# A change to a kernel

A Trainium2 kernel in Tile for eight cores. Each change is traced through the code before it is run; then its result is given, and at the end why.

## The inputs

From the reference program:

~~~python
kernel_name = 'mk_adaln_ffn_d1_seqx_r8_3f3190'
~~~

The reference program's inputs, by name, type and shape, before any split over the cores:

~~~text
x: bfloat16 [8, 256, 128]
cond_8: bfloat16 [8, 8]
L0_cond_skill_gate: bfloat16 [8, 128, 512]
L0_cond_skill_up: bfloat16 [8, 128, 512]
L0_cond_skill_down: bfloat16 [8, 512, 128]
L0_cond_shared_gate: bfloat16 [128, 512]
L0_cond_shared_up: bfloat16 [128, 512]
L0_cond_shared_down: bfloat16 [512, 128]
L0_ffn_shared_w1: bfloat16 [256, 128]
L0_ffn_shared_w2: bfloat16 [128, 256]
L0_ffn_expert_w1: bfloat16 [8, 256, 128]
L0_ffn_expert_w2: bfloat16 [8, 128, 256]
L0_ffn_router_w: bfloat16 [8, 128]
L0_ffn_ln_gamma: bfloat16 [128]
L0_ffn_ln_beta: bfloat16 [128]
~~~

## The kernel

This version passes the check below.

~~~python
from concourse import bass, mybir
from concourse.libnrt import ArmIdentity
from concourse.masks import make_identity
from concourse.kernels.custom_comms.operand import get_peer_info
BF = mybir.dt.bfloat16
F32 = mybir.dt.float32
U32 = mybir.dt.uint32
ACT = mybir.ActivationFunctionType
ALU = mybir.AluOpType
AX = mybir.AxisListType
ENG = mybir.EngineType
CORES = ("core_a", "core_b", "hbm")
def input_shard_spec():
    return {
        "x": (CORES, None, None),
        "cond_8": (CORES, None),
        "L0_ffn_expert_w1": (CORES, None, None),
        "L0_ffn_expert_w2": (CORES, None, None),
        "L0_ffn_shared_w1": (CORES, None),
        "L0_ffn_shared_w2": (CORES, None),
    }
def kernel(tc, ins, outs):
    nc = tc.nc
    ins = {k: v[:] for k, v in ins.items()}
    out = outs[0][:]
    PE, V, S, G, SP = nc.tensor, nc.vector, nc.scalar, nc.gpsimd, nc.sync
    skill = [ins["L0_cond_skill_" + n] for n in ("gate", "up", "down")]
    shared = [ins["L0_cond_shared_" + n] for n in ("gate", "up", "down")]
    arms = {}
    for k in range(128):
        a = ArmIdentity(k, n=128)
        arms[a.logical] = a
    gstage = [nc.dram_tensor(f"gstage{t}", [8, 128, 128], BF) for t in range(2)]
    with (
        tc.sbuf_pool(name="c", bufs=1) as cp,
        tc.sbuf_pool(name="w", bufs=4) as wp,
        tc.psum_pool(name="ps", bufs=2) as ps,
        tc.psum_pool(name="pa", bufs=1) as pa,
    ):
        wall = cp.tile([128, 8, 512], BF, name="wall")
        wall2 = cp.tile([128, 8, 64], BF, name="wall2")
        wloc = cp.tile([128, 512], BF, name="wloc")
        wloc2 = cp.tile([128, 64], BF, name="wloc2")
        osb = [cp.tile([128, 128], BF, name=f"osb{t}") for t in range(2)]
        lg = cp.tile([128, 8], BF, name="lg")
        x_sb = cp.tile([128, 256], BF, name="x_sb")
        raw = cp.tile([128, 768], BF, name="raw")
        mw = [[cp.tile([128, 512], BF, name=f"m{m}{n}") for n in "gud"] for m in range(3)]
        rw = cp.tile([8, 128], BF, name="rw")
        gam = cp.tile([128, 128], BF, name="gam")
        bet = cp.tile([1, 128], BF, name="bet")
        one = cp.tile([1, 128], BF, name="one")
        sm = cp.tile([128, 4], F32, name="sm")
        ident = cp.tile([128, 128], BF, name="ident")
        ident2 = cp.tile([128, 128], BF, name="ident2")
        iota = cp.tile([128, 8], U32, name="iota")
        mhalf = cp.tile([128, 1], F32, name="mhalf")
        warm = cp.tile([128, 1], F32, name="warm")
        wz = cp.tile([128, 512], BF, name="wz")
        cn = cp.tile([128, 4], F32, name="cn")
        sel = cp.tile([128, 2, 2, 128], BF, name="sel")
        with tc.manual_schedule(engines={ENG.PE, ENG.DVE, ENG.Activation, ENG.Pool, ENG.SP}):
            make_identity(nc, ident[:])
            G.dma_start(out=raw[0:32, 512:640], in_=ins["L0_ffn_shared_w1"])
            G.dma_start(out=raw[32:48, 512:768], in_=ins["L0_ffn_shared_w2"])
            SP.dma_start(out=lg[:], in_=ins["cond_8"].broadcast_to([128, 8]))
            SP.dma_start(out=x_sb[:], in_=ins["x"][0].rearrange("(p t) d -> p (t d)", t=2))
            SP.dma_start(out=raw[:, 0:256], in_=ins["L0_ffn_expert_w1"][0].rearrange("(p j) d -> p (j d)", j=2))
            SP.dma_start(out=mw[2][0][:], in_=shared[0])
            SP.dma_start(out=raw[:, 256:512], in_=ins["L0_ffn_expert_w2"][0])
            SP.dma_start(out=mw[2][1][:], in_=shared[1])
            V.memset(warm[:], 0.0)
            V.memset(wz[:].bitcast(U32), 0)
            V.memset(raw[0:32, 640:768], 0.0)
            V.memset(cn[:, 0:2], 0.5 / 128)
            V.memset(cn[:, 2:4], 0.5 / 256)
            V.memset(cn[0:32, 3:4], 0.5 / 128)
            V.memset(sm[:], 0.0)
            V.memset(one[:], 1.0)
            V.memset(sel[:].bitcast(U32), 0)
            cctx = tc.collective(
                replica_groups=[list(range(8))], shared_outs=[wall[:], wall2[:], gstage[0][:], gstage[1][:]], sems=4
            )
            with cctx as cc:
                s_w, s_w2, s_o = cc.sems[0], cc.sems[1], cc.sems[2:]
                S.activation(warm[:], warm[:], ACT.Gelu_apprx_tanh)
                mx = cp.tile([128, 8], BF, name="mx")
                ix = cp.tile([128, 8], U32, name="ix")
                df = cp.tile([128, 1], F32, name="df")
                th = cp.tile([128, 1], F32, name="th")
                wt = cp.tile([128, 2], F32, name="wt")
                V.max(out=mx[:], in_=lg[:])
                V.max_index(out=ix[:], in_max=mx[:], in_values=lg[:])
                V.tensor_tensor(out=df[:], in0=mx[:, 0:1], in1=mx[:, 1:2], op=ALU.subtract)
                def skill_src(n, v):
                    src = skill[n][bass.ds(v, 1)]
                    return (
                        src.rearrange("o h i -> (o h) i") if n < 2
                        else src.rearrange("o (p c) h -> (o p) (c h)", c=4)
                    )
                for e, eng in ((0, SP), (1, G)):
                    v = eng.value_load(ix[0:1, e : e + 1], min_val=0, max_val=7)
                    for n in range(3):
                        if e == 0 and n == 2:
                            SP.dma_start(out=rw[:], in_=ins["L0_ffn_router_w"])
                            SP.dma_start(out=mw[2][2][:], in_=shared[2].rearrange("(p c) h -> p (c h)", c=4))
                        eng.dma_start(out=mw[e][n][:], in_=skill_src(n, v))
                SP.dma_start(out=gam[:], in_=ins["L0_ffn_ln_gamma"].unsqueeze(0).broadcast_to([128, 128]))
                SP.dma_start(out=bet[:], in_=ins["L0_ffn_ln_beta"].unsqueeze(0))
                G.iota(iota[:], [[1, 8]], base=0, channel_multiplier=0)
                G.memset(mhalf[:], -0.5)
                wps = pa.tile([128, 512], F32, name="wps", tag="f")
                def spin(n, cols=512):
                    for _ in range(n):
                        PE.matmul(wps[:, :cols], lhsT=wz[:, 0:128], rhs=wz[:, :cols], start=True, stop=True)
                spin(5)
                xT = cp.tile([128, 256], BF, name="xT")
                xTw = cp.tile([128, 256], BF, name="xTw")
                ptx = pa.tile([128, 2, 128], BF, name="ptx", tag="pt")
                for t in range(2):
                    PE.transpose(ptx[:, t, :], x_sb[:, t * 128 : (t + 1) * 128], ident[:])
                hp = cp.tile([128, 4], F32, name="hp")
                hn = cp.tile([128, 4], F32, name="hn")
                junk = cp.tile([128, 256], BF, name="junk")
                qa = cp.tile([128, 768], BF, name="qa")
                qb = cp.tile([128, 768], BF, name="qb")
                def q_norm(lo, hi=None):
                    c = slice(lo, hi or lo + 1)
                    V.tensor_tensor(out=sm[:, c], in0=sm[:, c], in1=cn[:, c], op=ALU.mult)
                def q_half(lo, hi=None):
                    c = slice(lo, hi or lo + 1)
                    V.tensor_scalar(hp[:, c], sm[:, c], 0.5e-5, None, ALU.max)
                    V.tensor_scalar(hn[:, c], sm[:, c], 0.5e-5, -1.0, ALU.max, ALU.mult)
                def q_scale(lo, hi):
                    q_norm(lo, hi)
                    q_half(lo, hi)
                def q_cmp(i, neg, W=V):
                    lo, hi = ((0, 128), (128, 256), (256, 512), (512, 768))[i]
                    P = 48 if i == 3 else 128
                    q, h, op = ((qa, hp, ALU.is_gt), (qb, hn, ALU.is_lt))[neg]
                    W.tensor_scalar(q[:P, lo:hi], raw[:P, lo:hi], h[:P, i : i + 1], h[:P, i : i + 1], op, ALU.mult)
                def q_mm(out_ap, sl, P=128, r0=0):
                    for k, q in enumerate((qa, qb)):
                        PE.matmul(out_ap, lhsT=q[:P, sl], rhs=ident2[:P, r0:P], start=(k == 0), stop=(k == 1))
                y = [pa.tile([128, 128], F32, name=f"y{t}", tag=f"y{t}") for t in range(2)]
                hids = {}
                gps, ups, gas, ubs = {}, {}, {}, {}
                def mm_g(m, t):
                    gps[m, t] = gp = ps.tile([128, 4, 128], F32, name="gp", tag="g")
                    for c in range(4):
                        PE.matmul(
                            gp[:, c, :], lhsT=mw[m][0][:, c:512:4], rhs=xT[:, t * 128 : (t + 1) * 128], start=True, stop=True
                        )
                def mm_u(m, t):
                    xu = xTw if m == 0 else xT
                    ups[m, t] = up = ps.tile([128, 4, 128], F32, name="up", tag="u")
                    for c in range(4):
                        PE.matmul(
                            up[:, c, :], lhsT=mw[m][1][:, c:512:4], rhs=xu[:, t * 128 : (t + 1) * 128], start=True, stop=True
                        )
                def gelu(m, t):
                    gas[m, t] = ga = wp.tile([128, 512], BF, name="ga")
                    S.activation(ga[:], gps[m, t][:].rearrange("p a b -> p (a b)"), ACT.Gelu_apprx_tanh)
                def ucopy(m, t):
                    ubs[m, t] = ub = wp.tile([128, 512], BF, name="ub", bufs=2)
                    S.copy(ub[:], ups[m, t][:].rearrange("p a b -> p (a b)"))
                def mul(m, t):
                    hids[m, t] = hid = wp.tile([128, 4, 128], BF, name="hid")
                    hv = hid[:].rearrange("p a b -> p (a b)")
                    u = ubs[m, t][:] if (m, t) in ubs else ups[m, t][:].rearrange("p a b -> p (a b)")
                    if m != 1:
                        V.tensor_tensor(out=hv, in0=gas[m, t][:], in1=u, op=ALU.mult)
                    else:
                        V.scalar_tensor_tensor(hv, gas[m, t][:], wt[:, m : m + 1], u, ALU.mult, ALU.mult)
                def down(m, t):
                    for c in range(4):
                        PE.matmul(
                            y[t][:], lhsT=hids[m, t][:, c, :], rhs=mw[m][2][:, c * 128 : (c + 1) * 128],
                            start=(m == 2 and c == 0), stop=(m == 1 and c == 3),
                        )
                V.tensor_scalar(ident2[:], ident[:], 2.0, None, ALU.mult)
                V.tensor_reduce(
                    sm[:, 0:2], raw[:, 0:256].rearrange("p (j d) -> p j d", j=2), AX.X, ALU.add,
                    apply_absolute_value=True,
                )
                S.copy(xT[:].rearrange("d (p t) -> d t p", t=2), ptx[:])
                S.activation(junk[:48, :], raw[:48, 512:768], ACT.Abs, accum_out=sm[:48, 3:4])
                S.activation(junk[:], raw[:, 256:512], ACT.Abs, accum_out=sm[:, 2:3])
                S.activation(th[:], df[:], ACT.Tanh, scale=0.5)
                G.tensor_scalar(wt[:, 0:1], th[:], 0.5, 0.5, ALU.mult, ALU.add)
                G.tensor_scalar(wt[:, 1:2], th[:], -0.5, 0.5, ALU.mult, ALU.add)
                q_norm(0, 2)
                q_half(0, 2)
                q_cmp(0, 0)
                q_cmp(0, 1)
                q_cmp(1, 0)
                q_norm(2, 4)
                q_cmp(1, 1)
                q_half(2, 4)
                q_cmp(2, 0, G)
                mm_g(2, 0)
                gelu(2, 0)
                mm_g(2, 1)
                gelu(2, 1)
                mm_u(2, 0)
                mm_u(2, 1)
                q_cmp(2, 1)
                mul(2, 0)
                mul(2, 1)
                S.activation(xTw[:], xT[:], ACT.Copy, scale=wt[:, 0:1])
                mm_g(0, 0)
                gelu(0, 0)
                pq = pa.tile([128, 4, 128], F32, name="pq", tag="pt")
                for j in range(2):
                    q_mm(pq[:, j, :], slice(j * 128, (j + 1) * 128))
                mm_u(0, 0)
                mm_g(0, 1)
                gelu(0, 1)
                mm_u(0, 1)
                mul(0, 0)
                mm_g(1, 0)
                gelu(1, 0)
                for j in range(2):
                    q_mm(pq[:, 2 + j, :], slice(256 + j, 512, 2))
                S.copy(wloc[:], pq[:].rearrange("p a b -> p (a b)"))
                inc = cc.remote_dma_broadcast_einops(wall[:], wloc[:], remote_sem=s_w, repeat="R p f -> S p R f")
                q_cmp(3, 0, G)
                q_cmp(3, 1, G)
                down(2, 0)
                down(2, 1)
                mul(0, 1)
                mm_g(1, 1)
                gelu(1, 1)
                mm_u(1, 0)
                down(0, 0)
                mul(1, 0)
                mm_u(1, 1)
                down(0, 1)
                mul(1, 1)
                S.activation(warm[:], warm[:], ACT.Silu)
                down(1, 0)
                rwT = cp.tile([128, 8], BF, name="rwT")
                st = cp.tile([128, 2, 6], F32, name="st")
                mv = cp.tile([128, 2, 2], F32, name="mv")
                ve = cp.tile([128, 2], F32, name="ve")
                rs = cp.tile([128, 2], F32, name="rs")
                cen = cp.tile([128, 2, 128], BF, name="cen")
                dg = cp.tile([128, 2, 128], BF, name="dg")
                hT = [cp.tile([128, 128], BF, name=f"hT{t}") for t in range(2)]
                gm = cp.tile([128, 2], F32, name="gm")
                oh = cp.tile([128, 2, 8], U32, name="oh")
                dgt = cp.tile([128, 2, 128], BF, name="dgt")
                def ln_stats(t):
                    V.bn_stats(st[:, t, :], y[t][:])
                    V.bn_aggr(mv[:, t, :], st[:, t, :])
                def ln_pow(t):
                    V.tensor_scalar(ve[:, t : t + 1], mv[:, t, 1:2], 1e-5, None, ALU.add)
                    G.tensor_tensor(out=rs[:, t : t + 1], in0=ve[:, t : t + 1], in1=mhalf[:], op=ALU.pow)
                def ln_cen(t):
                    V.scalar_tensor_tensor(cen[:, t, :], y[t][:], mv[:, t, 0:1], gam[:], ALU.subtract, ALU.mult)
                def ln_diag(t):
                    V.tensor_scalar(dg[:, t, :], ident[:], rs[:, t : t + 1], None, ALU.mult)
                pth = {}
                def ln_beta(t):
                    pth[t] = pa.tile([128, 128], F32, name=f"pth{t}", tag=("pt", "f")[t])
                    PE.matmul(pth[t][:], lhsT=bet[:], rhs=one[:], start=True, stop=False)
                def ln_out(t):
                    p = pth[t]
                    PE.matmul(p[:], lhsT=cen[:, t, :], rhs=dg[:, t, :], start=False, stop=True)
                    (S.copy if t == 0 else V.tensor_copy)(hT[t][:], p[:])
                def router(t):
                    lp = pa.tile([128, 8], F32, name=f"lp{t}", tag="pt")[:]
                    m8, d8, t8, n8, e8 = (cp.tile([128, 8], F32, name=f"{n}{t}") for n in ("m8", "d8", "t8", "n8", "e8"))
                    i8 = cp.tile([128, 8], U32, name=f"i8{t}")
                    ss = cp.tile([128, 2], F32, name=f"ss{t}")
                    PE.matmul(lp, lhsT=hT[t][:], rhs=rwT[:], start=True, stop=True)
                    yield
                    V.max(out=m8[:], in_=lp)
                    yield
                    V.max_index(out=i8[:], in_max=m8[:], in_values=lp)
                    yield
                    V.tensor_tensor(out=d8[:], in0=lp, in1=m8[:, 0:1].broadcast_to([128, 8]), op=ALU.subtract)
                    S.activation(t8[:], d8[:], ACT.Tanh, scale=0.5)
                    yield
                    V.tensor_tensor(out=oh[:, t, :], in0=iota[:], in1=i8[:, 0:1].broadcast_to([128, 8]), op=ALU.is_equal)
                    yield
                    V.tensor_scalar(n8[:], t8[:], -1.0, 1.0, ALU.mult, ALU.add)
                    yield
                    V.reciprocal(n8[:], n8[:])
                    yield
                    V.scalar_tensor_tensor(e8[:], t8[:], 1.0, n8[:], ALU.add, ALU.mult, accum_out=ss[:, 0:1])
                    yield
                    V.reciprocal(gm[:, t : t + 1], ss[:, 0:1])
                    yield
                    V.tensor_scalar(dgt[:, t, :], ident[:], gm[:, t : t + 1], None, ALU.mult)
                    yield
                units = [(0, 1), (2, 3), (4, 5), (6, 7), (8,)]
                sv = {}
                zi = [0]
                def w1_of(e, j):
                    if e == 8:
                        return wsh[:, j * 128 : (j + 1) * 128]
                    return wall[:, e, j * 128 : (j + 1) * 128]
                def w2_of(e, j):
                    if e == 8:
                        return wall2[:, :, 32 + 16 * j : 48 + 16 * j]
                    return wall[:, e, 256 + j * 128 : 384 + j * 128]
                def ffn1(u, t):
                    n = zi[0]
                    zp = (pa if n % 3 == 2 else ps).tile([128, 2, 2, 128], F32, name="zp", tag=("g", "g", "y0")[n % 3])
                    for k, e in enumerate(units[u]):
                        for j in range(2):
                            PE.matmul(zp[:, k, j, :], lhsT=w1_of(e, j), rhs=hT[t][:], start=True, stop=True)
                    zi[0] += 1
                    n = len(units[u])
                    s = wp.tile([128, 2, 2, 128], BF, name="s", bufs=6)
                    for k in (0, 1) if (u, t) == (3, 1) else (slice(0, n),):
                        si, so = zp[:, k], s[:, k]
                        flat = "p b c -> p (b c)" if len(so.shape) == 3 else "p a b c -> p (a b c)"
                        S.activation(so.rearrange(flat), si.rearrange(flat), ACT.Silu)
                    sv[u, t] = s
                fin = {}
                oi = [0]
                def fin_start(t):
                    fin[t] = pa.tile([128, 128], F32, name=f"fin{t}", tag=("f", "pt")[t])
                    PE.matmul(fin[t][:], lhsT=xT[:, t * 128 : (t + 1) * 128], rhs=ident[:], start=True, stop=False)
                def ffn2(u, t):
                    s = sv[u, t]
                    n = oi[0]
                    oi[0] += 1
                    op = (pa if n % 3 == 2 else ps).tile([128, 2, 128], F32, name="op", tag=("u", "u", "y1")[n % 3])
                    for k, e in enumerate(units[u]):
                        for j in range(2):
                            PE.matmul(op[:, k, :], lhsT=s[:, k, j, :], rhs=w2_of(e, j), start=(j == 0), stop=(j == 1))
                    if (u, t) == (3, 1):
                        for k in range(2):
                            V.copy_predicated(
                                sel[:, t, k, :], oh[:, t, 2 * u + k : 2 * u + k + 1].broadcast_to([128, 128]), op[:, k, :]
                            )
                    else:
                        V.copy_predicated(
                            sel[:, t], oh[:, t, 2 * u : 2 * u + 2].unsqueeze(2).broadcast_to([128, 2, 128]), op[:]
                        )
                def finish(t):
                    for j in range(2):
                        PE.matmul(fin[t][:], lhsT=sv[4, t][:, 0, j, :], rhs=w2_of(8, j), start=False, stop=False)
                    for k in range(2):
                        PE.matmul(fin[t][:], lhsT=dgt[:, t, :], rhs=sel[:, t, k, :], start=False, stop=k == 1)
                    S.copy(osb[t][:], fin[t][:])
                rwp = pa.tile([128, 8], BF, name="rwp", tag="pt")
                PE.transpose(rwp[:], rw[:], ident[:8, :8])
                S.copy(rwT[:], rwp[:])
                down(1, 1)
                wps = ps.tile([128, 512], F32, name="wps2", tag="g")
                ln_beta(0)
                spin(3)
                pq2 = pa.tile([128, 64], F32, name="pq2", tag="f")
                q_mm(pq2[:, 0:48], slice(512, 640), 48)
                q_mm(pq2[:, 48:64], slice(640, 768), 48, 32)
                S.copy(wloc2[:], pq2[:])
                ln_stats(0)
                ln_pow(0)
                ln_cen(0)
                ln_stats(1)
                ln_diag(0)
                ln_pow(1)
                ln_cen(1)
                ln_diag(1)
                inc2 = cc.remote_dma_broadcast_einops(wall2[:], wloc2[:], remote_sem=s_w2, repeat="R p f -> S p R f")
                cc.wait_inc(s_w, inc, acquire=[wall[:]])
                cc.wait_inc(s_w2, inc2, acquire=[wall2[:]])
                wsh = cp.tile([128, 256], BF, name="wsh")
                G.tensor_copy(wsh[:].rearrange("p (r i) -> p r i", r=8), wall2[:, :, 0:32])
                ln_out(0)
                r0, r1 = router(0), router(1)
                def step(r, n=1):
                    for _ in range(n):
                        next(r)
                step(r0)
                ffn1(0, 0)
                step(r0, 3)
                ln_beta(1)
                ln_out(1)
                ffn1(1, 0)
                step(r0, 2)
                ffn1(2, 0)
                step(r1)
                fin_start(0)
                ffn2(0, 0)
                ffn1(3, 0)
                step(r0)
                step(r1)
                ffn2(1, 0)
                ffn1(4, 0)
                step(r0)
                step(r1, 2)
                ffn1(0, 1)
                ffn2(2, 0)
                step(r0)
                step(r1)
                ffn1(1, 1)
                ffn2(3, 0)
                step(r0)
                step(r1)
                fin_start(1)
                ffn1(2, 1)
                ffn2(0, 1)
                step(r1)
                ffn1(3, 1)
                finish(0)
                ffn2(1, 1)
                step(r1)
                ffn1(4, 1)
                ffn2(2, 1)
                step(r1, 2)
                ffn2(3, 1)
                finish(1)
                for arm in tc.SwitchCoreId([ENG.Pool, ENG.SP]):
                    me = arm.logical % 8
                    root = arms[arm.logical - me]
                    peer = get_peer_info(arm.pa, root.pa)
                    mask = peer.peer_dma_mask
                    if me:
                        for t in range(2):
                            cc.remote_dma(
                                gstage[t][me], osb[t][:], remote_sem=s_o[t],
                                pid=peer.peer_pid, routing_id=peer.peer_routing_id, dma_engine_mask=mask,
                            )
                    else:
                        for t in range(2):
                            rows = slice(t * 128, (t + 1) * 128)
                            SP.dma_start(out=out[0, rows, :], in_=osb[t][:])
                            cc.wait_inc(s_o[t], 3 * 16 + 4 * 8, acquire=[gstage[t][:]])
                            SP.dma_start(out=out[1:8, rows, :], in_=gstage[t][1:8])
~~~

## The check

Each version is built for the chip and then run in the instruction-level simulator with its race detector on. The run must end, and the outputs must be finite and agree with the reference within bounds. A version can fail by a data race, a semaphore race, a deadlock, NaN or inf, wrong values, a read of memory that it has not written, or a refusal by the build. The simulator fills memory that was never written with NaN and refuses most reads of bytes that still belong to an earlier tile. Tile gives a tile its slot at its first write; tiles of one tag take their slots in the order in which the code first writes them, while other ready work may be reordered; a deadlock over slots is found when the kernel is built.

## Change 1, to the kernel above

~~~diff
--- before.py
+++ after.py
@@ -213,30 +213,29 @@
                 pq = pa.tile([128, 4, 128], F32, name="pq", tag="pt")
                 for j in range(2):
                     q_mm(pq[:, j, :], slice(j * 128, (j + 1) * 128))
-                mm_u(0, 0)
                 mm_g(0, 1)
                 gelu(0, 1)
+                mm_u(0, 0)
+                mul(0, 0)
                 mm_u(0, 1)
-                mul(0, 0)
+                mul(0, 1)
                 mm_g(1, 0)
                 gelu(1, 0)
                 for j in range(2):
                     q_mm(pq[:, 2 + j, :], slice(256 + j, 512, 2))
+                q_cmp(3, 0, G)
                 S.copy(wloc[:], pq[:].rearrange("p a b -> p (a b)"))
                 inc = cc.remote_dma_broadcast_einops(wall[:], wloc[:], remote_sem=s_w, repeat="R p f -> S p R f")
-                q_cmp(3, 0, G)
-                q_cmp(3, 1, G)
+                mm_u(1, 0)
+                mul(1, 0)
+                mm_g(1, 1)
+                gelu(1, 1)
+                mm_u(1, 1)
+                mul(1, 1)
                 down(2, 0)
                 down(2, 1)
-                mul(0, 1)
-                mm_g(1, 1)
-                gelu(1, 1)
-                mm_u(1, 0)
                 down(0, 0)
-                mul(1, 0)
-                mm_u(1, 1)
                 down(0, 1)
-                mul(1, 1)
                 S.activation(warm[:], warm[:], ACT.Silu)
                 down(1, 0)
                 rwT = cp.tile([128, 8], BF, name="rwT")
@@ -354,10 +353,6 @@
                 wps = ps.tile([128, 512], F32, name="wps2", tag="g")
                 ln_beta(0)
                 spin(3)
-                pq2 = pa.tile([128, 64], F32, name="pq2", tag="f")
-                q_mm(pq2[:, 0:48], slice(512, 640), 48)
-                q_mm(pq2[:, 48:64], slice(640, 768), 48, 32)
-                S.copy(wloc2[:], pq2[:])
                 ln_stats(0)
                 ln_pow(0)
                 ln_cen(0)
@@ -366,11 +361,8 @@
                 ln_pow(1)
                 ln_cen(1)
                 ln_diag(1)
-                inc2 = cc.remote_dma_broadcast_einops(wall2[:], wloc2[:], remote_sem=s_w2, repeat="R p f -> S p R f")
+                q_cmp(3, 1, G)
                 cc.wait_inc(s_w, inc, acquire=[wall[:]])
-                cc.wait_inc(s_w2, inc2, acquire=[wall2[:]])
-                wsh = cp.tile([128, 256], BF, name="wsh")
-                G.tensor_copy(wsh[:].rearrange("p (r i) -> p r i", r=8), wall2[:, :, 0:32])
                 ln_out(0)
                 r0, r1 = router(0), router(1)
                 def step(r, n=1):
@@ -385,13 +377,20 @@
                 step(r0, 2)
                 ffn1(2, 0)
                 step(r1)
+                pq2 = pa.tile([128, 64], F32, name="pq2", tag="y1")
+                q_mm(pq2[:, 0:48], slice(512, 640), 48)
+                q_mm(pq2[:, 48:64], slice(640, 768), 48, 32)
+                S.copy(wloc2[:], pq2[:])
+                inc2 = cc.remote_dma_broadcast_einops(wall2[:], wloc2[:], remote_sem=s_w2, repeat="R p f -> S p R f")
+                cc.wait_inc(s_w2, inc2, acquire=[wall2[:]])
+                wsh = cp.tile([128, 256], BF, name="wsh")
+                G.tensor_copy(wsh[:].rearrange("p (r i) -> p r i", r=8), wall2[:, :, 0:32])
                 fin_start(0)
                 ffn2(0, 0)
                 ffn1(3, 0)
                 step(r0)
                 step(r1)
                 ffn2(1, 0)
-                ffn1(4, 0)
                 step(r0)
                 step(r1, 2)
                 ffn1(0, 1)
@@ -402,17 +401,17 @@
                 ffn2(3, 0)
                 step(r0)
                 step(r1)
+                ffn1(4, 0)
+                ffn1(2, 1)
                 fin_start(1)
-                ffn1(2, 1)
                 ffn2(0, 1)
                 step(r1)
                 ffn1(3, 1)
                 finish(0)
                 ffn2(1, 1)
-                step(r1)
+                step(r1, 3)
                 ffn1(4, 1)
                 ffn2(2, 1)
-                step(r1, 2)
                 ffn2(3, 1)
                 finish(1)
                 for arm in tc.SwitchCoreId([ENG.Pool, ENG.SP]):
~~~

### Trace

1. Hunks in order.
 - Expert phase: `mm_u(0,0)`, `mul(0,1)`, `mm_u(1,*)`, `mul(1,*)` and `mm_g(1,1)` move; all `down` calls now follow `mul(1,1)`. Tags g, u, ga, hid, y0, y1.
 - `q_cmp(3,0,G)` moves ahead of the first broadcast; `q_cmp(3,1,G)` moves to after `ln_diag(1)`.
 - `pq2`, `wloc2`, the second broadcast, its wait and `wsh` move behind `ffn1(2,0)`; `pq2` changes tag f to y1.
 - `ffn1(4,0)` moves behind `ffn2(3,0)`; `ffn1(2,1)` goes before `fin_start(1)`; r1 steps regroup.

2. PSUM g and u, two slots each. The g order is gp(2,0), (2,1), (0,0), (0,1), (1,0), (1,1). gp(0,1) needs gelu(2,1), gp(1,0) needs gelu(0,0), gp(1,1) needs gelu(0,1); each gelu is earlier on ScalarE. The u order is (2,0), (2,1), (0,0), (0,1), (1,0), (1,1): up(1,0) needs `mul(0,0)` and up(1,1) needs `mul(0,1)`, both now earlier on VectorE. The tag has a supplier at every turn.

3. Does `hid` run out? `hids[m, t] = hid = wp.tile(...)` has 4 slots. (2,0), (2,1), (0,0), (0,1) fill them, and `mul(1,0)` is the fifth write while `down(2,0)` stands later in the text. VectorE therefore stops at `mul(1,0)` until PE has finished `down(2,0)`. PE's work before that is mm_u(1,0), mm_g(1,1), mm_u(1,1). By step 2 these need mul(0,0), gelu(0,1), mul(0,1), none behind the stalled multiply. `down(2,0)` itself needs hid(2,0), mw[2][2] and the unused y0 slot. So PE reaches it, and `mul(1,1)` likewise gets hid(2,1)'s slot from `down(2,1)`. No cycle exists if order is kept per engine; an allocator going in strict text order over all engines would stick here, but other ready work may pass.

4. `ga` has 4 slots too. gelu(1,0) needs `mul(2,0)`, gelu(1,1) needs `mul(2,1)`; both precede the stall, so ScalarE does not join it.

5. Quantised data. `pq2` reads qa and qb rows 0:48, columns 512:768. They are written by `q_cmp(3,0,G)` and `q_cmp(3,1,G)`, both before `q_mm` in the text, with hp/hn from `q_half(2,4)`. The operands are SBUF, which GpSimd can use. The producers stand before the reads.

6. Tag y1: y[1], pq2, op for oi=2, op for oi=5. The last reader of y[1] is `ln_cen(1)`, ahead of pq2. pq2's reader is `S.copy(wloc2...)`, after the silu of ffn1(2,0) and before that of ffn1(3,0). oi=2 is `ffn2(2,0)`, later. The two `q_mm` groups in this bank are sequential, so the second `start=True` clears bits only after the first group ended; the Trainium skill's PSUM page says first_mm clears bits and not data. Tag f becomes wps, pth1, fin0, still ordered by `ln_out(1)`.

7. Can the wait for s_w ahead of the second send close a loop between cores? Each core sends wall without needing s_w or s_w2. Then s_w is met, ffn1 0 to 2 run, wloc2 is copied and the second send goes out; only then comes `wait_inc(s_w2, inc2...)`. Even with waits and sends all on Pool, nothing for wloc2 depends on a later Pool instruction. Each send keeps its own semaphore, so no increments mix.

8. wsh is read by ffn1(4,0) and ffn1(4,1), both after `G.tensor_copy(wsh...)`; wall2 is otherwise read only in `finish`. No read precedes its name.

9. ffn1 order is now (0,0),(1,0),(2,0),(3,0),(0,1),(1,1),(4,0),(2,1),(3,1),(4,1). zp tags are g,g,y0,g,g,y0,g,g,y0,g, each slot freed by an earlier silu. `s` has 6: the seventh needs s(0,0), read by `ffn2(0,0)` earlier; the eighth s(1,0), the ninth s(2,0), the tenth s(3,0), all already consumed. `finish(0)` has sv[4,0].

10. r1 steps: 1, 2, 3-4, 5, 6, 7, then 8-10: ten in all. oh[1] (step 5) precedes `ffn2(0,1)`; dgt[1] (step 10) precedes `finish(1)`; lp1's last read (step 4) precedes `fin_start(1)` on tag pt. r0 reaches step 10 before `finish(0)`.

11. Weighing: the riskiest access is the fifth `hid` write, closed by PE reaching `down(2,0)` without it. All other moved reads have earlier producers and the arithmetic is unchanged. A pass is forecast, with a build-time slot deadlock as the residual risk.

Verdict before the run: it passes the check (chance of passing: 73 in 100).

### Result

The version passed the check.

## Why change 1 passed

A near version read memory that it had not written, or went out of bounds:

~~~text
concourse.bass_interp.WorkerFailure: Worker process crashed during simulation: 2 (exit code 1), 5 (exit code 1), 8 (exit code 1)
Worker 2 raised RuntimeError: Attempt to read data for sbuf tensor wall_106 (id: 6) accessed memory that's uninitialized
(The other workers' errors are in this exception's `raised`, and on stderr.)
~~~

From that version to this one:

~~~diff
--- before.py
+++ after.py
@@ -363,4 +363,5 @@
                 ln_diag(1)
                 q_cmp(3, 1, G)
+                cc.wait_inc(s_w, inc, acquire=[wall[:]])
                 ln_out(0)
                 r0, r1 = router(0), router(1)
@@ -382,5 +383,4 @@
                 S.copy(wloc2[:], pq2[:])
                 inc2 = cc.remote_dma_broadcast_einops(wall2[:], wloc2[:], remote_sem=s_w2, repeat="R p f -> S p R f")
-                cc.wait_inc(s_w, inc, acquire=[wall[:]])
                 cc.wait_inc(s_w2, inc2, acquire=[wall2[:]])
                 wsh = cp.tile([128, 256], BF, name="wsh")
~~~

By default `cc.wait_inc` executes nothing where it stands. It makes this core's later accesses to the buffers in `acquire=`, not its earlier ones, wait for the count. Its place in the text therefore decides which reads of `wall` are protected.

The change moves the second broadcast and its wait behind `ffn1(2, 0)`, but leaves `cc.wait_inc(s_w, inc, acquire=[wall[:]])` ahead of `ln_out(0)`. `ffn1(0, 0)`, `ffn1(1, 0)` and `ffn1(2, 0)` read `wall` through `w1_of`, and all three come after that line.

In the near version the same line stood beside the `s_w2` wait, behind those three calls, and nothing tied their reads to the peers' pushes. Worker 2 raised "Attempt to read data for sbuf tensor wall_106 (id: 6) accessed memory that's uninitialized". The message names the tensor but not the instruction; the reader is likely a matmul of `ffn1(0, 0)`. The differing lines only move this declaration.

`wall2` could move safely because its readers, `G.tensor_copy(wsh...)` and `finish`, moved behind or already followed its wait. The fifth `hid` write also holds: PE reaches `down(2, 0)` without it.

On a chip. No chip run of this version is shown, and a pass in the simulator leaves that open.

The trace in hindsight. The pass was forecast, but the place where the near version broke was only brushed. Step 7 says "Then s_w is met, ffn1 0 to 2 run" without noting that the declaration's place gives that order, and step 8 checks only `wall2`.

Step 9 is false in "each slot freed by an earlier silu". That holds for seven of the ten `zp` tiles. The first takes a slot last read by `gelu(1, 1)`, the second follows the `wps2` spin, and the third takes y0 after `ln_cen(0)`.

Step 3 left open how strictly the allocator follows the text, though its "other ready work may pass" restates the check's own rule. The pass settles that doubt for the build. The counts in steps 2, 4, 6 and 10 hold.

To carry over. When a change moves a broadcast and its `cc.wait_inc` later, check for each receive buffer that its own `acquire=` line still precedes the first read in the text, since the declaration protects only later accesses.
